# A change to a kernel

A Trainium2 kernel in raw Bass. Each change is traced through the code before it is run; then its result is given, and at the end why.

## The inputs

The reference program's inputs, by name, type and shape:

~~~text
x: float32 [6250, 256]
src: int32 [100000]
dst: int32 [100000]
edge_attr_64: float32 [100000, 64]
edge_type_6: int32 [100000]
edge_weight: float32 [100000]
node_type_3: int32 [6250]
L0_gnn_ln_g: float32 [256]
L0_gnn_ln_b: float32 [256]
L0_gnn_Wq: float32 [256, 256]
L0_gnn_bq: float32 [256]
L0_gnn_Wk: float32 [256, 256]
L0_gnn_bk: float32 [256]
L0_gnn_Wv: float32 [256, 256]
L0_gnn_bv: float32 [256]
L0_gnn_Wo: float32 [256, 256]
L0_gnn_bo: float32 [256]
L0_gnn_Wdk: float32 [256, 64]
L0_gnn_bdk: float32 [256]
L0_gnn_Wdv: float32 [256, 64]
L0_gnn_bdv: float32 [256]
L1_gnn_Wk: float32 [3, 256, 256]
L1_gnn_bk: float32 [3, 256]
L1_gnn_Wq: float32 [3, 256, 256]
L1_gnn_bq: float32 [3, 256]
L1_gnn_Wv: float32 [3, 256, 256]
L1_gnn_bv: float32 [3, 256]
L1_gnn_Wa: float32 [3, 256, 256]
L1_gnn_ba: float32 [3, 256]
L1_gnn_rel_pri: float32 [6, 4]
L1_gnn_rel_att: float32 [6, 4, 64, 64]
L1_gnn_rel_msg: float32 [6, 4, 64, 64]
L1_gnn_skip: float32 [3]
L1_gnn_ln_g: float32 [3, 256]
L1_gnn_ln_b: float32 [3, 256]
~~~

## The kernel

This version passes the check below. Parts that the changes do not touch are left out, as marked.

~~~python
from contextlib import ExitStack
import numpy as np
import concourse.bass as bass
from concourse import mybir
F32 = mybir.dt.float32
F32R = mybir.dt.float32r
BF16 = mybir.dt.bfloat16
I32 = mybir.dt.int32
ALU = mybir.AluOpType
ACT = mybir.ActivationFunctionType
AX = mybir.AxisListType.X
ds = bass.ds
P = 128
N, E, D, R = 6250, 100000, 256, 64
TYPES, RELS, HEADS = 3, 6, 4
DK = D // HEADS
HALF = D // P
EPS = 1e-5
CUTOFF = 5.0
SUB = 21
SEG = SUB * RELS
PER_GROUP = 6
GROUP = SUB * PER_GROUP
GROUPS = -(-N // GROUP)
SUBS = GROUPS * PER_GROUP
# ... lines 26 to 28 left out
PER_PART = 800
EP = P * PER_PART
REAL_PARTS = E // PER_PART
T0, T1 = 4, 3
CH0, CH1 = T0 * P, T1 * P
U = 8
BIG = 2.0 ** 100
FLOOR = -1e25
MIN_STEPS = 3
PARTS = 3
# ... lines 39 to 46 left out
    def slot(self, depth):
        return self.off % depth
    def prev(self, n=1):
        return Item(self.i, self.off - n, self.unroll)
    def count(self, lag=0, per=1, extra=0):
        if isinstance(self.i, int):
            return (self.unroll * self.i + self.off + 1 - lag) * per + extra
        return self.i * (self.unroll * per) + ((self.off + 1 - lag) * per + extra)
# ... lines 55 to 59 left out
def wait(eng, sem, item, lag=0, per=1, extra=0):
    value = item.count(lag, per, extra)
    if not (isinstance(value, int) and value <= 0):
        eng.wait_ge(sem, value)
def hold(eng, held, sem, value):
    eng.wait_ge(sem, value)
    eng.sem_inc(held, 1)
# ... lines 67 to 87 left out
def run_chunks(eng, steps, stages):
    most = max(lag for lag, _ in stages)
    for s in range(2 * U):
        for lag, f in stages:
            if s >= lag:
                f(Item(s // U, s % U - lag, U))
    with eng.Fori(2, steps) as i:
        for u in range(U):
            for lag, f in stages:
                f(Item(i, u - lag, U))
    for e in range(most):
        for lag, f in stages:
            if e < lag:
                f(Item(steps, e - lag, U))
def halves(ap):
    return ap.rearrange("(c p) n -> p c n", p=P)
def build(nc, x, rec, edge_feat_t, node_type, w0, out):
    with ExitStack() as top:
        def sem(name):
            return nc.alloc_semaphore(name=name)
        def sems(name, n):
            return [sem(f"{name}{k}") for k in range(n)]
        def keep(name, shape, dt=F32):
            return top.enter_context(nc.sbuf_tensor(name, shape, dt))
# ... lines 112 to 125 left out
        iota = keep("iota", [P, GROUP])
        eps, one, minus_big = keep("eps", [P, 1]), keep("one", [P, 1]), keep("minus_big", [P, 1])
# ... lines 128 to 132 left out
        before = nc.snapshot_sems()
# ... lines 134 to 138 left out
        c.update(w1=w1, w1_loaded=w1_loaded)
# ... lines 140 to 145 left out
def prepare(nc, c):
    sem = c["sem"]
    w0 = c["w0"]
    ROW = PER_PART // MINI
    with ExitStack() as ctx:
        def sb(name, shape, dt=F32):
            return ctx.enter_context(nc.sbuf_tensor(name, shape, dt))
        rec_in = sb("rec_in", [P, PER_PART, 4], I32)
        rec_out = sb("rec_out", [P, PER_PART, 4])
        key = sb("key", [P, PER_PART])
# ... lines 156 to 163 left out
        junk = sb("junk", [P, 2, REAL_PARTS])
# ... lines 165 to 182 left out
        zeros = sb("sort_zeros", [GROUP, GROUPS])
# ... lines 184 to 201 left out
        filled = sem("prep_filled")
# ... lines 203 to 213 left out
        with nc.Block() as block:
# ... lines 215 to 278 left out
            def _(dve):
# ... lines 280 to 321 left out
                dst, src, kind = rec_in[:, :, 1], rec_in[:, :, 0], rec_in[:, :, 2]
# ... lines 323 to 411 left out
def nodes_0(nc, c):
    sem, sems = c["sem"], c["sems"]
    w0 = c["w0"]
    UN = 4
    with ExitStack() as ctx:
        def sb(name, shape, dt=F32):
            return ctx.enter_context(nc.sbuf_tensor(name, shape, dt))
        def ps(name, shape):
            return ctx.enter_context(nc.psum_tensor(name, shape, F32))
# ... lines 421 to 454 left out
        held = sem("node0_held")
        with nc.Block() as block:
            @block.sync
            def _(sp):
# ... lines 459 to 486 left out
            def _(pool):
# ... lines 488 to 503 left out
            def _(act):
                act.wait_ge(w_loaded, 80)
                def root(a):
                    def f(it):
                        k = it.slot(4)
                        wait(act, mean_ready[a], it)
                        wait(act, shift_ready[a], it, 4)
                        act.activation(std[a][k][:], mv[a][k][:, 1:2], ACT.Sqrt,
                                       bias=c["eps"][0:GROUP, :]).then_inc(std_ready[a], 1)
                    return f
                def relu(it):
# ... lines 515 to 518 left out
                    act.activation(hs[k][:], xs[k][:], ACT.Relu, bias=shift[0][k][:],
                                   scale=rstd[0][k][:]).then_inc(h_ready, 1)
                def norm(it):
# ... lines 522 to 524 left out
                    act.activation(xn[k][:], hs[k][:], ACT.Identity, bias=shift[1][k][:],
                                   scale=rstd[1][k][:]).then_inc(xn_ready, 1)
                def affine(it):
# ... lines 528 to 530 left out
                    for j in range(HALF):
                        act.activation(xnT[k][:, j, :], xnT_p[k % 2][:, j, :], ACT.Identity, bias=beta_t[:, j:j + 1],
                                       scale=gamma_t[:, j:j + 1]).then_inc(xnT_ready, 1)
# ... lines 534 to 546 left out
            def _(dve):
# ... lines 548 to 557 left out
                    def f(it):
                        k = it.slot(4)
                        if a == 0:
                            wait_slot(dve, x_loaded, it)
                        else:
                            wait(dve, h_ready, it)
                        dve.bn_stats(stat[a][k][:], src[k][:]).then_inc(stat_ready[a], 1)
                    return f
                def moments(a):
                    def f(it):
                        k = it.slot(4)
                        wait(dve, stat_ready[a], it)
                        dve.sem_inc(held, 1)
                        wait(dve, shift_ready[a], it, 4)
                        dve.sem_inc(held, 1)
                        dve.bn_aggr(mv[a][k][:], stat[a][k][:]).then_inc(mean_ready[a], 1)
                    return f
                def inverse(a):
                    def f(it):
                        k = it.slot(4)
                        wait(dve, std_ready[a], it)
                        wait(dve, h_ready if a == 0 else xn_ready, it, 4)
                        dve.reciprocal(rstd[a][k][:], std[a][k][:]).then_inc(rstd_ready[a], 1)
                    return f
                def offset(a):
                    def f(it):
                        k = it.slot(4)
                        wait(dve, rstd_ready[a], it)
                        dve.scalar_tensor_tensor(shift[a][k][:], mv[a][k][:, 0:1], -1.0, rstd[a][k][:],
                                                 ALU.mult, ALU.mult).then_inc(shift_ready[a], 1)
# ... lines 588 to 607 left out
            def _(pe):
# ... lines 609 to 629 left out
def edges_0(nc, c):
    sem, sems = c["sem"], c["sems"]
    w0 = c["w0"]
    with ExitStack() as ctx:
        def sb(name, shape, dt=F32):
            return ctx.enter_context(nc.sbuf_tensor(name, shape, dt))
        def ps(name, shape):
            return ctx.enter_context(nc.psum_tensor(name, shape, F32))
        LAST = 96
# ... lines 639 to 642 left out
        rec = [sb(f"rec{k}", [P, T0, 4]) for k in range(U)]
        feat = [sb(f"feat{k}", [R, CH0]) for k in range(U)]
        parts = [sb(f"parts{k}", [P, CH0], F32R) for k in range(2)]
        lead = [sb(f"feat_lead{k}", [LAST + 1, CH0], F32R) for k in range(2)]
        ones = sb("edge_ones", [LAST + 1 - R, CH0])
# ... lines 648 to 650 left out
        local = [sb(f"local{k}", [P, T0]) for k in range(2)]
        hot = [sb(f"hot{k}", [P, T0, GROUP]) for k in range(4)]
        hotT = [sb(f"hotT{k}", [GROUP, T0, P], BF16) for k in range(2)]
# ... lines 654 to 661 left out
        qe_p = ps("qe_p", [P, T0, D])
        hotT_p = ps("hotT_p", [GROUP, T0, P])
        sum_p = ps("sum_p", [GROUP, 2, D])
        w_loaded, filled = sem("w_edge_loaded"), sem("edge0_filled")
# ... lines 666 to 668 left out
        local_ready, hot_ready = sem("local_ready"), sem("hot_ready")
        hotT_turned, hotT_ready = sem("hotT_turned"), sem("hotT_ready")
# ... lines 671 to 674 left out
        stored, held = sem("total_stored"), sem("edge0_held")
        LOADS = 3
        def first_of(s):
            return q_blk[s][:, PARTS * D:Q_ROW].bitcast(F32)
        with nc.Block() as block:
            @block.sync
            def _(sp):
# ... lines 682 to 685 left out
                steps = chunk_steps(sp, c["steps0"])
# ... lines 687 to 733 left out
            def _(pool):
                steps = chunk_steps(pool, c["steps0"])
                def gather(it):
# ... lines 737 to 756 left out
            def _(act):
                steps = chunk_steps(act, c["steps0"])
# ... lines 759 to 782 left out
            def _(dve):
# ... lines 784 to 799 left out
                steps = chunk_steps(dve, c["steps0"])
                def locate(it):
                    k, s = it.slot(2), it.slot(U)
                    wait_slot(dve, loaded, it, LOADS)
                    wait(dve, total_ready, it, U)
                    last = s if isinstance(it.i, int) and it.index == 0 else it.prev().slot(U)
                    dve.tensor_scalar(keep[s][:], first_of(s)[0:GROUP], first_of(last)[0:GROUP], None, ALU.is_equal)
                    wait(dve, hot_ready, it, 2)
                    dve.tensor_scalar(local[k][:], rec[s][:, :, 1], first_of(s), None,
                                      ALU.subtract).then_inc(local_ready, 1)
                def one_hot(it):
                    wait(dve, local_ready, it)
                    wait(dve, msg_summed, it, 4)
                    dve.tensor_tensor(hot[it.slot(4)][:],
                                      c["iota"][:].rearrange("p (o n) -> p o n", o=1).to_broadcast([P, T0, GROUP]),
                                      local[it.slot(2)][:].rearrange("p (t o) -> p t o", o=1).to_broadcast(
                                          [P, T0, GROUP]), ALU.is_equal).then_inc(hot_ready, 1)
                def q_times_k(it):
# ... lines 818 to 821 left out
                def scores(it):
# ... lines 823 to 838 left out
                def weights(it):
# ... lines 840 to 853 left out
            def _(pe):
                pe.wait_ge(w_ready, 1)
                steps = chunk_steps(pe, c["steps0"])
# ... lines 857 to 871 left out
                def q_of_edges(it):
# ... lines 873 to 889 left out
def nodes_1(nc, c):
    sem, sems = c["sem"], c["sems"]
    w0 = c["w0"]
    UN = 4
    KINDS = TYPES * HALF
    with ExitStack() as ctx:
        def sb(name, shape, dt=F32):
            return ctx.enter_context(nc.sbuf_tensor(name, shape, dt))
        def ps(name, shape):
            return ctx.enter_context(nc.psum_tensor(name, shape, F32))
# ... lines 900 to 902 left out
        bias = sb("b_kvq", [P, TYPES, 3 * D])
# ... lines 904 to 920 left out
        qrel = [sb(f"qrel{k}", [P, RELS * D]) for k in range(2)]
# ... lines 922 to 941 left out
        held = sem("node1_held")
        qrel_rows = c["qrel_d"].rearrange("(n r) d -> n (r d)", r=RELS)
        def rounds(eng, sem_list, it, depth, per=16):
# ... lines 945 to 949 left out
        with nc.Block() as block:
            @block.sync
            def _(sp):
# ... lines 953 to 955 left out
                def load_in(it):
                    k = it.slot(UN)
                    rows = ds(it.index * P, P)
# ... lines 959 to 961 left out
                def load_out(it):
                    k = it.slot(UN)
                    rows = ds(it.index * P, P)
# ... lines 965 to 970 left out
                def store_x(it):
                    k = it.slot(UN)
                    rows = ds(it.index * P, P)
# ... lines 974 to 983 left out
            def _(pool):
                def gather(it):
# ... lines 986 to 1013 left out
            def _(act):
# ... lines 1015 to 1033 left out
                def h_lead(it):
# ... lines 1035 to 1037 left out
                    act.copy(hT_lead[k][:], hT_p[:]).then_inc(hT_lead_ready, 1)
                def q_lead(it):
# ... lines 1040 to 1042 left out
                    act.copy(qT_lead[k][:], qT_p).then_inc(qT_lead_ready, 1)
# ... lines 1044 to 1053 left out
            def _(dve):
# ... lines 1055 to 1059 left out
                dve.tensor_tensor(w_rest[:], w_raw[:], w_lead[:], ALU.subtract).then_inc(w_ready, 1)
                dve.wait_ge(scaled, RELS * HALF)
                dve.wait_ge(w_lead_ready, 2)
                dve.tensor_tensor(a_rest[:], a_raw[:], a_lead[:], ALU.subtract).then_inc(w_ready, 1)
# ... lines 1064 to 1077 left out
                def scale(it):
# ... lines 1079 to 1085 left out
                def h_rest(it):
# ... lines 1087 to 1089 left out
                    dve.tensor_tensor(hT_rest[k][:], hT_p[:], hT_lead[k][:], ALU.subtract).then_inc(hT_split, 1)
# ... lines 1091 to 1107 left out
                def q_rest(it):
# ... lines 1109 to 1111 left out
                    dve.tensor_tensor(qT_rest[k][:], qT_p, qT_lead[k][:], ALU.subtract).then_inc(qT_split, 1)
                def rel_out(it):
# ... lines 1114 to 1116 left out
                    dve.tensor_copy(qrel[k][:, 0:2 * D], rel_p[0][:].rearrange("n r d -> n (r d)")).then_inc(rel_dve, 1)
# ... lines 1118 to 1120 left out
            def _(pe):
# ... lines 1122 to 1143 left out
                def project(it):
# ... lines 1145 to 1150 left out
                    def sum_parts(dst, cols):
                        for a in range(HALF):
                            lead, rest = hT_lead[k][:, a, :], hT_rest[k][:, a, :]
# ... lines 1154 to 1159 left out
                    sum_parts(kv_p[:], slice(0, 2 * D)).then_inc(kv_summed, 1)
                    wait(pe, qT_split, it, 1)
                    sum_parts(q_p[:, 0, :], slice(2 * D, 3 * D)).then_inc(q_summed, 1)
# ... lines 1163 to 1167 left out
                def relate(it):
# ... lines 1169 to 1172 left out
                    for pair in range(PAIRS):
                        rels = slice(2 * pair, 2 * pair + 2)
# ... lines 1175 to 1177 left out
                            pe.matmul(dst, qT_lead[k][:, a, :], a_rest[:, a, rels, :], start=False, stop=False)
                            ins = pe.matmul(dst, qT_rest[k][:, a, :], a_lead[:, a, rels, :], start=False, stop=True)
                    ins.then_inc(rel_summed, 1)
                run_stages(pe, BATCHES, ((6, turn_q), (2, out_project), (4, turn_h), (5, project), (1, turn_agg),
                                         (7, relate)), UN)
def edges_1(nc, c):
    sem, sems = c["sem"], c["sems"]
    w0 = c["w0"]
    with ExitStack() as ctx:
        def sb(name, shape, dt=F32):
# ... lines 1188 to 1211 stand in the diff
        drop = [sb(f"drop{k}", [SEG, HEADS]) for k in range(U)]
        fade = [sb(f"fade{k}", [SEG, HEADS]) for k in range(U)]
        diff = [sb(f"diff{k}", [P, T1, HEADS]) for k in range(2)]
        capped = [sb(f"capped{k}", [P, T1, HEADS]) for k in range(2)]
        wv = [sb(f"wv{k}", [P, T1, HEADS, DK + 1]) for k in range(2)]
# ... lines 1217 to 1229 stand in the diff
        top_ready, old_ready, peak_ready, drop_ready = sem("top_ready"), sem("old_ready"), sem("peak_ready"), sem("drop_ready")
        of_edge_ready, diff_ready, capped_ready = sem("peak_of_edge"), sem("diff_ready"), sem("capped_ready")
# ... lines 1232 to 1242 stand in the diff
                used = [sp.alloc_register(f"used1{k}") for k in range(U)]
                sp.reg_mov(blk, 0)
                sp.reg_mov(k_in, 0)
                def load(it):
                    k = it.slot(U)
                    b = sp.snap(blk, min_val=0, max_val=SUBS)
                    sp.reg_load((first, n), c["runs1"][0:1, ds(b, 1), :])
                    sp.reg_mul(at, k_in, CH1 // MINI)
                    sp.reg_add(at, at, first)
                    sp.reg_mul(at, at, MINI)
                    edge = sp.snap(at, min_val=0, max_val=EP - CH1)
                    sp.reg_alu(row, blk, SUBS - 1, ALU.min)
                    sub = sp.snap(row, min_val=0, max_val=SUBS - 1)
# ... lines 1256 to 1261 left out
                    sp.dma_start(qrel[k][:], c["qrel_d"][ds(sub * SEG, SEG), :]).then_inc(loaded[k], 16)
                    sp.dma_start(key[k][:], c["key_d"][:, ds(edge, CH1)].to_broadcast([SEG, CH1])
                                 ).then_inc(loaded[k], 16)
                    sp.dma_start(par[k][:], w0["par1"][ds(flag * P, P), ds(sub * 3, 3)]).then_inc(loaded[k], 16)
# ... lines 1266 to 1269 left out
                    sp.reg_alu(blk, blk, SUBS, ALU.min)
                    sp.reg_alu(done, 1, done, ALU.subtract)
                    sp.reg_mul(k_in, k_in, done)
                def store(it):
                    k = it.slot(U)
                    b = sp.snap(used[k], min_val=0, max_val=SUBS)
                    wait(sp, acc_ready, it)
                    sp.sem_inc(held, 1)
                    wait(sp, stored, it, 1, per=16)
                    sp.sem_inc(held, 1)
                    sp.dma_start(c["acc_d"][ds(b * SEG, SEG), :], acc[k][:].rearrange("s h e -> s (h e)")
                                 ).then_inc(stored, 16)
                run_chunks(sp, steps, ((0, load), (6, store)))
                sp.wait_ge(stored, Item(steps, -1, U).count(per=16))
# ... lines 1284 to 1299 stand in the diff
                    pool.sem_inc(held, 1)
                    wait(pool, wv_ready, it, U)
                    pool.sem_inc(held, 1)
                    for t in range(T1):
                        pool.indirect_dma_start(
                            kv[k][:, t, :], None, c["kv1_d"],
                            bass.IndirectOffsetOnAxis(ap=rec[k][:, t, 0:1].bitcast(I32), axis=0)
                        ).then_inc(gathered[k], 16)
                def fade_acc(it):
                    s, last = it.slot(U), it.prev().slot(U)
                    hold(pool, held, fade_ready, it.count())
                    wait(pool, acc_ready, it, 1)
# ... lines 1312 to 1348 stand in the diff
                        for h in range(HEADS):
# ... lines 1350 to 1374 stand in the diff
                    wait_slot(dve, gathered, it, T1)
                    wait(dve, score_ready, it, 2)
                    dve.tensor_tensor(qk[k][:].rearrange("p t h e -> p t (h e)"), qe_p[:, 0:T1, :], kv[s][:, :, 0:D],
                                      ALU.mult).then_inc(qk_ready, 1)
                def scores(it):
# ... lines 1380 to 1429 stand in the diff
                    wait(dve, top_ready, it, per=HEADS)
                    wait(dve, of_edge_ready, it, U)
                    dve.scalar_tensor_tensor(peak[s][:], top[s][:], FLOOR, old[s][:], ALU.max,
                                             ALU.max).then_inc(peak_ready, 1)
                def peak_drop(it):
                    s = it.slot(U)
                    wait(dve, peak_ready, it)
                    wait(dve, fade_ready, it, U)
                    dve.tensor_tensor(drop[s][:], old[s][:], peak[s][:], ALU.subtract).then_inc(drop_ready, 1)
                def below_peak(it):
                    wait(dve, of_edge_ready, it)
                    wait(dve, capped_ready, it, 2)
                    dve.tensor_tensor(diff[it.slot(2)][:], score[it.slot(4)][:], peak_p[:],
                                      ALU.subtract).then_inc(diff_ready, 1)
# ... lines 1444 to 1488 stand in the diff
                    k = it.slot(4)
# ... lines 1490 to 1496 stand in the diff
                    k, s = it.slot(2), it.slot(U)
                    wait(pe, wv_ready, it)
                    wait(pe, hot_ready, it)
                    wait(pe, acc_ready, it, 1)
                    for t in range(T1):
# ... lines 1502 to 1508 stand in the diff
    w0 = c["w0"]
    UN = 4
    KINDS = TYPES * HALF
    ROW = HEADS * (DK + 1)
    with ExitStack() as ctx:
        def sb(name, shape, dt=F32):
            return ctx.enter_context(nc.sbuf_tensor(name, shape, dt))
        def ps(name, shape):
            return ctx.enter_context(nc.psum_tensor(name, shape, F32))
# ... lines 1518 to 1533 left out
        count = [sb(f"count{k}", [P, 1]) for k in range(UN)]
# ... lines 1535 to 1565 left out
        stored, held = sems("out_stored", UN), sem("out_held")
# ... lines 1567 to 1576 left out
        with nc.Block() as block:
            @block.sync
            def _(sp):
                for dst, src in ((m_rel[:], w0["m_rel"]), (w_raw[:], w0["w_a"].rearrange("(a p) n -> p a n", p=P)),
# ... lines 1581 to 1583 left out
                    sp.dma_start(dst, src).then_inc(w_loaded, 16)
                def load_in(it):
                    k = it.slot(UN)
                    rows = ds(it.index * P, P)
                    rounds(sp, gathered, it)
                    sp.sem_inc(held, 1)
                    sp.dma_start(who_in[k][:], c["who_d"][rows, :]).then_inc(who_in_loaded[k], 16)
                def load_x(it):
                    k = it.slot(UN)
                    rows = ds(it.index * P, P)
                    wait(sp, under_ready, it, UN)
                    sp.sem_inc(held, 1)
                    sp.dma_start(x1h1[k][:], c["x1h1_d"][rows, :]).then_inc(x_loaded[k], 16)
                def load_out(it):
                    k = it.slot(UN)
                    rows = ds(it.index * P, P)
                    rounds(sp, stored, it)
                    sp.sem_inc(held, 1)
                    sp.dma_start(who_out[k][:], c["who_d"][rows, :]).then_inc(who_out_loaded[k], 16)
# ... lines 1603 to 1606 left out
            def _(pool):
                kind = pool.alloc_register("kind_pool")
                pool.wait_ge(w_ready, 2)
                def gather(it):
# ... lines 1611 to 1644 left out
            def _(act):
                act.wait_ge(w_loaded, 16 * WEIGHTS)
                act.activation(gain[:], skip[:], ACT.Sigmoid).then_inc(gain_ready, 1)
                def mean_out(it):
                    k = it.slot(2)
                    wait(act, tT_summed, it, 2)
                    for pair in range(PAIRS):
                        act.wait_ge(meanT_turned, it.count(1, PAIRS, pair + 1))
                        act.copy(meanT[k][:, 2 * pair:2 * pair + 2], meanT_p[pair][:]).then_inc(meanT_ready, 1)
# ... lines 1654 to 1663 left out
                def norm(it):
# ... lines 1665 to 1667 left out
                    act.activation(normed[k][:], mixed[k][:], ACT.Identity, bias=shift[k][:],
                                   scale=rstd_here[k][:]).then_inc(normed_ready, 1)
                run_stages(act, BATCHES, ((2, mean_out), (5, norm), (3, sum_out), (4, root)), UN)
            @block.vector
            def _(dve):
# ... lines 1673 to 1691 left out
                def inverses(it):
# ... lines 1693 to 1698 left out
                    dve.tensor_reduce(count[s][:], here[k][:], AX, ALU.add).then_inc(count_ready, 1)
                def means(it):
# ... lines 1701 to 1703 left out
                    wait(dve, meanT_turned, it, 2, per=PAIRS)
                    dve.tensor_tensor(mean[k][:].rearrange("n r (h e) -> n (r h) e", e=DK), of_heads(s)[:, :, 0:DK],
                                      inv[k][:].rearrange("n (m o) -> n m o", o=1).to_broadcast(
                                          [P, RELS * HEADS, DK]), ALU.mult).then_inc(mean_ready, 1)
                def at_least_one(it):
# ... lines 1709 to 1712 left out
                    dve.tensor_scalar(most[k][:], count[k][:], 1.0, None, ALU.max).then_inc(most_ready, 1)
# ... lines 1714 to 1717 left out
                    dve.tensor_scalar(absent[k][:], count[k][:], 0.5, None, ALU.is_lt).then_inc(present_ready, 1)
# ... lines 1719 to 1772 left out
                def scale(it):
# ... lines 1774 to 1793 left out
            def _(pe):
# ... lines 1795 to 1797 left out
                def turn(it):
                    k = it.slot(2)
                    wait(pe, mean_ready, it)
                    for pair in range(PAIRS):
                        if not (isinstance(it.i, int) and it.index == 0):
                            pe.wait_ge(meanT_ready, it.count(2, PAIRS, pair + 1))
# ... lines 1804 to 1808 left out
                def relate(it):
                    k = it.slot(2)
                    wait(pe, meanT_ready, it, per=PAIRS)
# ... lines 1812 to 1827 left out
def device_arrays(a):
    def f(name):
        return np.ascontiguousarray(a[name])
    def padded(v, n, fill=0):
        out = np.full((n,) + v.shape[1:], fill, v.dtype)
        out[:v.shape[0]] = v
        return out
    rec = np.empty((EP, 4), np.int32)
    rec[:, 0] = padded(f("src").astype(np.int32, copy=False), EP)
    rec[:, 1] = padded(f("dst").astype(np.int32, copy=False), EP, RELS * N)
    rec[:, 2] = padded(f("edge_type_6").astype(np.int32, copy=False), EP)
    rec[:, 3] = padded(f("edge_weight"), EP).view(np.int32)
    a_rel, m_rel = np.zeros((P, HALF, RELS, P), np.float32), np.zeros((P, RELS, HALF, P), np.float32)
    prior = np.empty((P, HALF, RELS), np.float32)
    for h in range(HEADS):
        rows = slice(h % 2 * DK, h % 2 * DK + DK)
        for r in range(RELS):
            a_rel[rows, h // 2, r, rows] = f("L1_gnn_rel_att")[r, h].T
# ... lines 1846 to 1852 stand in the diff
    for h in range(HEADS):
        spread_head[:, h, h, :] = 1.0
    return {
        "x": padded(f("x"), NP),
        "rec": rec,
        "edge_feat_t": np.ascontiguousarray(padded(f("edge_attr_64"), EP).T),
        "node_type": padded(f("node_type_3").astype(np.int32, copy=False), NP)[None, :],
        "w_qkv": np.concatenate([f("L0_gnn_Wq").T, f("L0_gnn_Wk").T, f("L0_gnn_Wv").T], 1),
        "b_qkv": np.concatenate([f("L0_gnn_bq"), f("L0_gnn_bk"), f("L0_gnn_bv")])[None, :],
        "b_o": f("L0_gnn_bo")[None, :],
        "gamma_t": np.ascontiguousarray(f("L0_gnn_ln_g").reshape(HALF, P).T),
        "beta_t": np.ascontiguousarray(f("L0_gnn_ln_b").reshape(HALF, P).T),
        "w_edge": np.concatenate([f("L0_gnn_Wdk").T, f("L0_gnn_Wdv").T], 1),
        "b_edge": np.concatenate([f("L0_gnn_bdk"), f("L0_gnn_bdv")])[None, :],
# ... lines 1867 to 1900 left out
~~~

## The check

Each version is built for the chip and then run in the instruction-level simulator with its race detector on. The run must end, and the outputs must be finite and agree with the reference within bounds. A version can fail by a data race, a semaphore race, a deadlock, NaN or inf, wrong values, a read of memory that it has not written, or a refusal by the build. The simulator fills memory that was never written with NaN and refuses most reads of bytes that still belong to an earlier tile.

## Change 1, to the kernel above

~~~diff
--- before.py
+++ after.py
@@ -1188,24 +1188,26 @@
             return ctx.enter_context(nc.sbuf_tensor(name, shape, dt))
         def ps(name, shape, dt=F32):
             return ctx.enter_context(nc.psum_tensor(name, shape, dt))
-        spread_head = sb("spread_head", [HEADS * PARTS, HEADS, SEG], BF16)
+        LANE = 32
+        spread_head = sb("spread_head", [T1 * LANE, HEADS, SEG], BF16)
+        zeros = sb("edge1_zeros", [P, T1, HEADS])
         identity = sb("ident_bf16", [P, P], BF16)
+        WARM = 6
+        ones = sb("warm_ones", [P, D], BF16)
         rec = [sb(f"rec1{k}", [P, T1, 4]) for k in range(U)]
         key = [sb(f"key{k}", [SEG, CH1]) for k in range(U)]
         qrel = [sb(f"qrel1{k}", [SEG, D]) for k in range(U)]
         par = [sb(f"par1{k}", [P, 3]) for k in range(U)]
         kv = [sb(f"kv1c{k}", [P, T1, 2 * D]) for k in range(U)]
-        dist = [sb(f"dist{k}", [SEG, CH1]) for k in range(2)]
-        mask = [sb(f"mask{k}", [SEG, CH1]) for k in range(4)]
-        local = [sb(f"local1{k}", [P, T1]) for k in range(2)]
+        far = [sb(f"far{k}", [SEG, T1, P]) for k in range(4)]
         hot = [sb(f"hot1{k}", [P, T1, SEG]) for k in range(U)]
-        hotT = [sb(f"hotT1{k}", [SEG, CH1]) for k in range(4)]
+        hotT = [sb(f"hotT1{k}", [SEG, T1, P]) for k in range(4)]
         qk = [sb(f"qk1{k}", [P, T1, HEADS, DK]) for k in range(2)]
         score = [sb(f"score{k}", [P, T1, HEADS]) for k in range(4)]
-        rest = [[sb(f"score_rest{k}{j}", [P, T1, HEADS]) for j in range(PARTS - 1)] for k in range(2)]
-        parts = [sb(f"score_parts{k}", [P, T1, PARTS, HEADS], BF16) for k in range(2)]
-        partsT = [sb(f"score_partsT{k}", [PARTS * HEADS, CH1], BF16) for k in range(2)]
-        junk = [sb(f"masked_scores{k}", [SEG, HEADS, CH1]) for k in range(2)]
+        rest = [sb(f"score_rest{k}", [P, T1, HEADS]) for k in range(2)]
+        parts = [sb(f"score_parts{k}", [P, T1, LANE], BF16) for k in range(2)]
+        partsT = [sb(f"score_partsT{k}", [T1 * LANE, P], BF16) for k in range(2)]
+        junk = [sb(f"masked_scores{k}", [SEG, HEADS, T1, P]) for k in range(2)]
         top = [sb(f"top{k}", [SEG, HEADS]) for k in range(U)]
         old = [sb(f"old{k}", [SEG, HEADS]) for k in range(U)]
         peak = [sb(f"peak{k}", [SEG, HEADS]) for k in range(U)]
@@ -1217,13 +1219,13 @@
         faded = [sb(f"faded{k}", [SEG, HEADS, DK + 1]) for k in range(2)]
         acc = [sb(f"acc{k}", [SEG, HEADS, DK + 1]) for k in range(U)]
         qe_p = ps("qe1_p", [P, 4, D])
-        score_p = ps("score_p", [SEG, HEADS, CH1])
-        partsT_p = ps("partsT_p", [PARTS * HEADS, CH1], BF16)
+        score_p = ps("score_p", [SEG, T1, HEADS, P])
+        partsT_p = ps("partsT_p", [T1 * LANE, P], BF16)
         peak_p = ps("peak_p", [P, T1, HEADS])
         sum_p = ps("sum1_p", [SEG, HEADS, DK + 1])
         const_loaded, filled = sem("edge1_consts"), sem("edge1_filled")
         loaded, gathered = sems("edge1_loaded", U), sems("kv1_gathered", U)
-        dist_ready, mask_ready, local_ready, hot_ready, hotT_ready = sem("dist1"), sem("mask1"), sem("local1"), sem("hot1"), sem("hotT1")
+        far_ready, hot_ready, hotT_ready = sem("far1"), sem("hot1"), sem("hotT1")
         qe_ready, qk_ready, score_ready = sem("qe1"), sem("qk1"), sem("score1")
         split_ready = sem("score_split")
         partsT_turned, partsT_ready, spread_ready = sem("partsT_turned"), sem("partsT_ready"), sem("score_spread")
@@ -1232,11 +1234,13 @@
         weight_ready, fade_ready, wv_ready = sem("weight1"), sem("fade_ready"), sem("wv_ready")
         summed, faded_ready, acc_ready = sem("wv_summed"), sem("faded_ready"), sem("acc_ready")
         stored, held = sem("acc_stored"), sem("edge1_held")
-        LOADS = 4
+        LOADS, FILLS = 4, U + 5
         with nc.Block() as block:
             @block.sync
             def _(sp):
-                sp.dma_start(spread_head[:], w0["spread_head"]).then_inc(const_loaded, 16)
+                for t in range(T1):
+                    sp.dma_start(spread_head[t * LANE:t * LANE + PARTS * HEADS, :, :],
+                                 w0["spread_head"]).then_inc(const_loaded, 16)
                 steps = chunk_steps(sp, c["steps1"])
                 blk, k_in, first, n, at, row, later, done = (sp.alloc_register(name + "1") for name in (
                     "blk", "k_in", "first", "n", "at", "row", "later", "done"))
@@ -1284,16 +1288,8 @@
                 sp.sem_inc(held, 1)
             @block.gpsimd
             def _(pool):
-                pool.wait_ge(filled, U + 1)
+                pool.wait_ge(filled, FILLS)
                 steps = chunk_steps(pool, c["steps1"])
-                def one_hot(it):
-                    hold(pool, held, local_ready, it.count())
-                    wait(pool, summed, it, U)
-                    pool.sem_inc(held, 1)
-                    for t in range(T1):
-                        ins = pool.tensor_scalar(hot[it.slot(U)][:, t, :], c["iota"][:],
-                                                 local[it.slot(2)][:, t:t + 1], None, ALU.is_equal)
-                    ins.then_inc(hot_ready, 1)
                 def gather(it):
                     k = it.slot(U)
                     wait_slot(pool, loaded, it, LOADS)
@@ -1312,37 +1308,45 @@
                     pool.sem_inc(held, 1)
                     pool.tensor_tensor(faded[it.slot(2)][:], acc[last][:], fade[s][:].rearrange(
                         "s (h o) -> s h o", o=1).to_broadcast([SEG, HEADS, DK + 1]), ALU.mult).then_inc(faded_ready, 1)
-                run_chunks(pool, steps, ((5, fade_acc), (1, one_hot), (0, gather)))
+                def part(k, j):
+                    return parts[k][:, :, j * HEADS:(j + 1) * HEADS]
+                def split_scores(it):
+                    k, n = it.slot(2), it.slot(4)
+                    hold(pool, held, score_ready, it.count())
+                    wait(pool, partsT_turned, it, 2)
+                    pool.sem_inc(held, 1)
+                    pool.tensor_copy(part(k, 0), score[n][:]).then_inc(split_ready, 1)
+                    pool.wait_ge(split_ready, it.count(1, 4, 1))
+                    pool.sem_inc(held, 1)
+                    pool.tensor_tensor(rest[k][:], score[n][:], part(k, 0), ALU.subtract).then_inc(split_ready, 1)
+                    hold(pool, held, split_ready, it.count(1, 4, 2))
+                    pool.tensor_copy(part(k, 1), rest[k][:]).then_inc(split_ready, 1)
+                    pool.wait_ge(split_ready, it.count(1, 4, 3))
+                    pool.sem_inc(held, 1)
+                    pool.tensor_tensor(part(k, 2), rest[k][:], part(k, 1), ALU.subtract).then_inc(split_ready, 1)
+                run_chunks(pool, steps, ((5, fade_acc), (2, split_scores), (0, gather)))
             @block.scalar
             def _(act):
                 steps = chunk_steps(act, c["steps1"])
                 def distances(it):
-                    s = it.slot(U)
+                    s, k = it.slot(U), it.slot(4)
                     wait_slot(act, loaded, it, LOADS)
-                    wait(act, hotT_ready, it, 2)
-                    act.activation(dist[it.slot(2)][:].rearrange("s (t p) -> s t p", p=P),
-                                   key[s][:].rearrange("s (p t) -> s t p", t=T1), ACT.Abs,
-                                   bias=par[s][0:SEG, 0:1]).then_inc(dist_ready, 1)
+                    wait(act, top_ready, it, 4, per=HEADS)
+                    act.activation(far[k][:], key[s][:].rearrange("s (p t) -> s t p", t=T1), ACT.Abs,
+                                   bias=par[s][0:SEG, 0:1], scale=BIG).then_inc(far_ready, 1)
                 def transposed_hot(it):
-                    wait(act, dist_ready, it)
+                    k = it.slot(4)
+                    wait(act, far_ready, it)
                     wait(act, of_edge_ready, it, 4)
-                    wait(act, mask_ready, it, 4)
-                    act.activation(hotT[it.slot(4)][:], dist[it.slot(2)][:], ACT.Relu, bias=c["one"][0:SEG, :],
-                                   scale=-1.0).then_inc(hotT_ready, 1)
-                def masks(it):
-                    k = it.slot(4)
-                    wait(act, hotT_ready, it)
-                    wait(act, top_ready, it, 4, per=HEADS)
-                    act.activation(mask[k][:], hotT[k][:], ACT.Identity, bias=c["minus_big"][0:SEG, :],
-                                   scale=BIG).then_inc(mask_ready, 1)
+                    act.activation(hotT[k][:], far[k][:], ACT.Relu, bias=c["one"][0:SEG, :],
+                                   scale=-1.0 / BIG).then_inc(hotT_ready, 1)
                 def weights(it):
-                    k, s = it.slot(2), it.slot(U)
+                    k = it.slot(2)
                     wait(act, capped_ready, it)
                     wait(act, summed, it, 2)
                     act.activation(wv[k][:, :, :, DK], capped[k][:], ACT.Exp).then_inc(weight_ready, 1)
-                    wait(act, drop_ready, it)
-                    wait(act, faded_ready, it, U)
-                    act.activation(fade[s][:], drop[s][:], ACT.Exp).then_inc(fade_ready, 1)
+                def weigh(it):
+                    k, s = it.slot(2), it.slot(U)
                     wait(act, weight_ready, it)
                     wait_slot(act, gathered, it, T1)
                     for t in range(T1):
@@ -1350,25 +1354,37 @@
                             ins = act.activation(wv[k][:, t, h, 0:DK], kv[s][:, t, D + h * DK:D + (h + 1) * DK],
                                                  ACT.Copy, scale=wv[k][:, t, h, DK:DK + 1])
                     ins.then_inc(wv_ready, 1)
+                def fades(it):
+                    s = it.slot(U)
+                    wait(act, drop_ready, it)
+                    wait(act, faded_ready, it, U)
+                    act.activation(fade[s][:], drop[s][:], ACT.Exp).then_inc(fade_ready, 1)
                 def partsT_out(it):
                     wait(act, partsT_turned, it)
                     wait(act, spread_ready, it, 2)
                     act.copy(partsT[it.slot(2)][:], partsT_p[:]).then_inc(partsT_ready, 1)
-                run_chunks(act, steps, ((1, transposed_hot), (2, masks), (0, distances), (4, weights), (2, partsT_out)))
+                run_chunks(act, steps, ((4, weights), (4, weigh), (2, partsT_out), (0, distances), (0, transposed_hot),
+                                        (4, fades)))
             @block.vector
             def _(dve):
                 for k in range(U):
                     dve.memset(peak[k][:], 0.0)
                     dve.memset(acc[k][:], 0.0).then_inc(filled, 1)
+                dve.memset(zeros[:], 0.0).then_inc(filled, 1)
+                for k in range(2):
+                    dve.memset(parts[k][:], 0.0).then_inc(filled, 1)
+                dve.memset(ones[:], 1.0).then_inc(filled, 1)
                 dve.tensor_copy(identity[:], c["ident"][:]).then_inc(filled, 1)
-                dve.wait_ge(filled, U + 1)
+                dve.wait_ge(filled, FILLS)
                 steps = chunk_steps(dve, c["steps1"])
-                def locate(it):
+                def one_hot(it):
                     s = it.slot(U)
                     wait_slot(dve, loaded, it, LOADS)
-                    wait(dve, hot_ready, it, 2)
-                    dve.tensor_scalar(local[it.slot(2)][:], rec[s][:, :, 2], par[s][:, 1:2], None,
-                                      ALU.subtract).then_inc(local_ready, 1)
+                    wait(dve, summed, it, U)
+                    dve.scalar_tensor_tensor(hot[s][:],
+                                             c["iota"][:].rearrange("p (o n) -> p o n", o=1).to_broadcast([P, T1, SEG]),
+                                             par[s][:, 1:2], rec[s][:, :, 2:3].to_broadcast([P, T1, SEG]),
+                                             ALU.add, ALU.is_equal).then_inc(hot_ready, 1)
                 def q_times_k(it):
                     k, s = it.slot(2), it.slot(U)
                     wait(dve, qe_ready, it)
@@ -1380,50 +1396,25 @@
                     wait(dve, qk_ready, it)
                     wait(dve, diff_ready, it, 4)
                     dve.tensor_reduce(score[it.slot(4)][:], qk[it.slot(2)][:], AX, ALU.add).then_inc(score_ready, 1)
-                def lead_part(j):
-                    def f(it):
-                        k = it.slot(2)
-                        if j == 0:
-                            wait(dve, score_ready, it)
-                            wait(dve, partsT_turned, it, 2)
-                        else:
-                            dve.wait_ge(split_ready, it.count(1, 4, 2 * j))
-                        src = score[it.slot(4)] if j == 0 else rest[k][j - 1]
-                        dve.tensor_copy(parts[k][:, :, j, :], src[:]).then_inc(split_ready, 1)
-                    return f
-                def rest_part(j):
-                    def f(it):
-                        k = it.slot(2)
-                        dve.wait_ge(split_ready, it.count(1, 4, 2 * j + 1))
-                        src = score[it.slot(4)] if j == 0 else rest[k][j - 1]
-                        if j == 0:
-                            dve.tensor_tensor(rest[k][0][:], src[:], parts[k][:, :, j, :],
-                                              ALU.subtract).then_inc(split_ready, 1)
-                        else:
-                            dve.tensor_tensor(parts[k][:, :, j + 1, :], src[:], parts[k][:, :, j, :],
-                                              ALU.subtract).then_inc(split_ready, 1)
-                    return f
-                def maxima(h):
-                    def f(it):
-                        k, s = it.slot(2), it.slot(U)
-                        if h == 0:
-                            wait(dve, spread_ready, it)
-                            dve.sem_inc(held, 1)
-                            wait(dve, mask_ready, it)
-                            dve.sem_inc(held, 1)
-                            wait(dve, top_ready, it, 2, per=HEADS)
-                            dve.sem_inc(held, 1)
-                            wait(dve, peak_ready, it, U)
-                            dve.sem_inc(held, 1)
-                        dve.tensor_tensor_reduce(junk[k][:, h, :], score_p[:, h, :], mask[it.slot(4)][:], 1.0, -BIG,
-                                                 ALU.add, ALU.max, top[s][:, h:h + 1]).then_inc(top_ready, 1)
-                    return f
+                def maxima(it):
+                    k, s = it.slot(2), it.slot(U)
+                    wait(dve, spread_ready, it)
+                    dve.sem_inc(held, 1)
+                    wait(dve, far_ready, it)
+                    dve.sem_inc(held, 1)
+                    wait(dve, top_ready, it, 2, per=HEADS)
+                    dve.sem_inc(held, 1)
+                    wait(dve, peak_ready, it, U)
+                    dve.sem_inc(held, 1)
+                    for h in range(HEADS):
+                        dve.tensor_tensor_reduce(junk[k][:, h], score_p[:, :, h, :], far[it.slot(4)][:], 1.0, -BIG,
+                                                 ALU.subtract, ALU.max, top[s][:, h:h + 1]).then_inc(top_ready, 1)
                 def old_peak(it):
                     s = it.slot(U)
                     wait(dve, drop_ready, it, U)
                     wait(dve, peak_ready, it, 1)
-                    dve.tensor_scalar(old[s][:], peak[it.prev().slot(U)][:], par[s][0:SEG, 2:3], None,
-                                      ALU.add).then_inc(old_ready, 1)
+                    dve.tensor_tensor(old[s][:], peak[it.prev().slot(U)][:],
+                                      par[s][0:SEG, 2:3].to_broadcast([SEG, HEADS]), ALU.add).then_inc(old_ready, 1)
                 def new_peak(it):
                     s = it.slot(U)
                     wait(dve, old_ready, it)
@@ -1444,45 +1435,44 @@
                 def cap(it):
                     wait(dve, diff_ready, it)
                     wait(dve, weight_ready, it, 2)
-                    dve.tensor_scalar(capped[it.slot(2)][:], diff[it.slot(2)][:], 0.0, None,
+                    dve.tensor_tensor(capped[it.slot(2)][:], diff[it.slot(2)][:], zeros[:],
                                       ALU.min).then_inc(capped_ready, 1)
                 def add_acc(it):
                     wait(dve, summed, it)
                     wait(dve, faded_ready, it)
                     wait(dve, stored, it, U, per=16)
                     dve.tensor_tensor(acc[it.slot(U)][:], faded[it.slot(2)][:], sum_p[:], ALU.add).then_inc(acc_ready, 1)
-                run_chunks(dve, steps, ((2, q_times_k), (4, below_peak), (2, scores), (4, cap), (0, locate),
-                                        (3, maxima(0)), (2, lead_part(0)), (3, maxima(1)), (2, rest_part(0)),
-                                        (3, maxima(2)), (2, lead_part(1)), (3, maxima(3)), (2, rest_part(1)),
-                                        (3, old_peak), (5, add_acc), (3, new_peak), (3, peak_drop)))
+                run_chunks(dve, steps, ((2, q_times_k), (3, old_peak), (4, below_peak), (2, scores), (4, cap),
+                                        (3, maxima), (5, add_acc), (3, new_peak), (0, one_hot), (3, peak_drop)))
             @block.tensor
             def _(pe):
-                pe.wait_ge(const_loaded, 16)
-                pe.wait_ge(filled, U + 1)
+                pe.wait_ge(const_loaded, 16 * T1)
+                pe.wait_ge(filled, FILLS)
                 steps = chunk_steps(pe, c["steps1"])
                 def q_of_edges(it):
                     k, s = it.slot(4), it.slot(U)
                     wait(pe, hotT_ready, it)
                     wait(pe, qk_ready, it, 1)
                     for t in range(T1):
-                        ins = pe.matmul(qe_p[:, t, :], hotT[k][:, t * P:(t + 1) * P], qrel[s][:], start=True, stop=True)
+                        ins = pe.matmul(qe_p[:, t, :], hotT[k][:, t, :], qrel[s][:], start=True, stop=True)
                     ins.then_inc(qe_ready, 1)
+                def keep_warm(it):
+                    for _ in range(WARM):
+                        pe.matmul(qe_p[:, T1, :], identity[:], ones[:], start=True, stop=True)
                 def turn_parts(it):
                     k = it.slot(2)
                     wait(pe, split_ready, it, per=4)
                     wait(pe, partsT_ready, it, 1)
-                    for t in range(T1):
-                        ins = pe.transpose(partsT_p[:, t * P:(t + 1) * P],
-                                           parts[k][:, t].rearrange("p j h -> p (j h)"), identity[:])
-                    ins.then_inc(partsT_turned, 1)
+                    pe.transpose(partsT_p[:], parts[k][:].rearrange("p t c -> p (t c)"),
+                                 identity[:]).then_inc(partsT_turned, 1)
                 def spread(it):
                     k = it.slot(2)
                     wait(pe, partsT_ready, it)
                     wait(pe, top_ready, it, 1, per=HEADS)
                     for h in range(HEADS):
                         for t in range(T1):
-                            cols = slice(t * P, (t + 1) * P)
-                            ins = pe.matmul(score_p[:, h, cols], spread_head[:, h, :], partsT[k][:, cols],
+                            rows = slice(t * LANE, t * LANE + PARTS * HEADS)
+                            ins = pe.matmul(score_p[:, t, h, :], spread_head[rows, h, :], partsT[k][rows, :],
                                             start=True, stop=True)
                     ins.then_inc(spread_ready, 1)
                 def peaks_of_edges(it):
@@ -1490,7 +1480,7 @@
                     wait(pe, peak_ready, it)
                     wait(pe, diff_ready, it, 1)
                     for t in range(T1):
-                        ins = pe.matmul(peak_p[:, t, :], hotT[k][:, t * P:(t + 1) * P], peak[it.slot(U)][:],
+                        ins = pe.matmul(peak_p[:, t, :], hotT[k][:, t, :], peak[it.slot(U)][:],
                                         start=True, stop=True)
                     ins.then_inc(of_edge_ready, 1)
                 def sum_values(it):
@@ -1502,7 +1492,7 @@
                         ins = pe.matmul(sum_p[:], hot[s][:, t, :], wv[k][:, t].rearrange("p h e -> p (h e)"),
                                         start=t == 0, stop=t == T1 - 1)
                     ins.then_inc(summed, 1)
-                run_chunks(pe, steps, ((5, sum_values), (1, q_of_edges), (2, turn_parts), (3, peaks_of_edges),
+                run_chunks(pe, steps, ((5, sum_values), (1, q_of_edges), (0, keep_warm), (2, turn_parts), (3, peaks_of_edges),
                                        (2, spread)))
 def nodes_out(nc, c):
     sem, sems = c["sem"], c["sems"]
@@ -1846,7 +1836,7 @@
             m_rel[rows, r, h // 2, rows] = f("L1_gnn_rel_msg")[r, h]
             prior[rows, h // 2, r] = f("L1_gnn_rel_pri")[r, h]
     par1 = np.zeros((2, P, SUBS, 3), np.float32)
-    par1[:, :, :, 0] = -(np.arange(P)[:, None] + SEG * np.arange(SUBS))
+    par1[:, :, :, 0] = -BIG * (np.arange(P)[:, None] + SEG * np.arange(SUBS))
     par1[:, :, :, 1] = SEG * np.arange(SUBS)
     par1[0, :, :, 2] = -BIG
     spread_head = np.zeros((PARTS, HEADS, HEADS, SEG), np.float32)
~~~

### Trace

1. Hunks in order.
 - Allocations: `spread_head` grows to 96 rows. `zeros`, `ones`, `far` (4 slots) and a 32-lane `parts` arrive; `dist`, `mask` and `local` go.
 - PSUM: `score_p` becomes [SEG, T1, HEADS, P] and `partsT_p` [96, P] BF16; `qe_p` stays [P, 4, D].
 - Semaphores: `far_ready` replaces three; `FILLS = U + 5`.
 - sync: three loads of `spread_head`.
 - pool: `one_hot` leaves, `split_scores` enters at lag 2.
 - ACT: `distances` yields a scaled `far`, `masks` goes, `weights` splits into three stages, new order.
 - DVE: new fills, `one_hot` in one instruction, `maxima` in one stage, new order.
 - PE: `keep_warm` at lag 0 writes `qe_p[:, T1, :]`; one transpose per item; `spread` works on row groups.
 - Host: `par1[..., 0]` is scaled by BIG.

2. Fill count. U increments come from `acc`, 1 from `zeros`, 2 from `parts`, 1 from `ones`, 1 from `identity`: U + 5. Pool, DVE and PE all wait for `FILLS`. `const_loaded` reaches 48 after three DMAs and PE waits for `16 * T1` = 48. Both agree.

3. Is any lane of `parts` unwritten when the transpose reads all 96 columns? `dve.memset(parts[k][:], 0.0)` covers lanes 12 to 31 of each group; lanes 0 to 11 are rewritten by `split_scores`. `spread` reads rows 0–11, 32–43 and 64–75 of both `spread_head` and `partsT`, exactly the rows that the three DMAs fill. No NaN enters there.

4. `spread` and banks. `score_p` has 3·4·128·4 = 6144 bytes, and one t takes 4·128·4 = 2048, one bank if the tensor starts on a bank. Row group t = 0, 1, 2 starts at partition 0, 32, 64, so each row tile writes its own bank. The Trainium skill's PSUM page bars different row tiles from one bank at one time; this layout keeps to that. Each output is 128 columns with `start=True` and `stop=True`, so nothing accumulates across a cleared bit.

5. Values. `far` = |BIG·key − BIG·seg| = BIG·d for integer d, exact since BIG is a power of two. d stays below 2^18, so `far` stays below 2^118, finite. `hotT` = relu(1 − d): 1 at d = 0, else 0. `maxima` takes score − 0 on a match and about −BIG elsewhere, with start −BIG; the old mask gave the same peak. `one_hot` tests iota + par[1] == rec[2], integers below 2^24, equal to the old test of rec − par against iota. `min` with `zeros` and the broadcast add in `old_peak` keep their values.

6. `far` slots. For item 4, `distances` writes slot 0 after `top_ready` ≥ (4+1−4)·4 = 4, so the four reads of item 0 are over. The ACT read of item 0 by `transposed_hot` led to `hotT_ready`, `qe_ready`, score, spread and then top, so it is over as well. `maxima` waits for `far_ready`.

7. `split_scores`. For item 0 the waits are `split_ready` 1, 2, 3 and PE waits for 4; for item 1 they are 5, 6, 7 and 8. Every increment comes from pool, in a chain. The `parts` slot is reused after `partsT_turned` of two items before. `rest` is last read before that turn. `score` slot 0 is overwritten by item 4 after `diff_ready` of item 0, which follows the split by way of spread, peak and `peak_p`. Pool touches SBUF only.

8. Deadlock? Take step s. DVE `q_times_k(s-2)` needs PE's step s−1. `maxima(s-3)` needs `spread(s-3)` of PE step s−1, which needs `partsT_out(s-3)` of ACT step s−1; before that ACT runs `weights(s-5)`, needing `cap(s-5)` of DVE step s−1, placed ahead of what follows. `peaks_of_edges(s-4)` of PE step s−1 needs `new_peak(s-4)` of DVE step s−1. `add_acc(s-5)` needs `sum_values(s-5)`, first in PE step s, and `fade_acc(s-5)`, fed by `fades(s-5)` of ACT step s−1, whose `peak_drop(s-5)` is DVE step s−2. `split_scores(s-2)` needs `scores(s-2)` of DVE step s, ahead of `maxima`. PE's `q_of_edges(s-1)` needs `q_times_k(s-2)` of DVE step s, whose wait on PE is for earlier PE work. No cycle is found.

9. `weigh` reads the column written by `weights` after waiting for `weight_ready`; `wv` is freed by `summed` two items back. `fade` slots are held by `faded_ready` with U. `hot` slot reuse waits for `summed` eight items back. These all hold.

10. `keep_warm`: `pe.matmul(qe_p[:, T1, :], identity[:], ones[:], start=True, stop=True)`, six times, with no wait and no increment. Operands are legal: bf16, 128×128 and 128×256, filled before `FILLS`. Which bank? One index of `qe_p` is 256·4 = 1024 bytes. Indices 0 and 1 take the first 2 KiB; indices 2 and 3 take the second. T1 = 3, so the warm matmuls write the second half of the bank that holds `qe_p[:, 2, :]`. The tensor is 4 KiB; its base must leave each 1024-byte output inside a bank, and a natural bank-aligned base gives this pairing.

11. Who reads that bank? DVE: `dve.tensor_tensor(qk..., qe_p[:, 0:T1, :], kv...)`, after `wait(dve, qe_ready, it)`. PE order within a step is `sum_values`, `q_of_edges`, `keep_warm`. At s = 1: `q_of_edges(0)` increments `qe_ready` to 1 on its last matmul, then `keep_warm(1)` issues six matmuls at once. DVE's `q_times_k(0)` stands at its step 2, needing only `qe_ready` ≥ 1 plus `gathered`. Nothing on DVE's path waits for the warm matmuls.

12. Does a later wait order them by chance? In a middle step s, `q_of_edges(s-1)` waits for `qk_ready` of s−2, so the previous read is over before `keep_warm(s)`. The next read, `q_times_k(s-1)`, needs `qe_ready` of s−1 alone, which is raised before `keep_warm(s)`. DVE's step s waits on `summed(s-5)`, which is also ahead of it on PE. So the read and the six writes are unordered on every trip. Bytes differ, but the PSUM page states that a TensorE write and a VectorE read in one bank and quadrant collide whatever the columns. Both touch all four quadrants.

13. Remaining: SBUF shrinks, since `mask` becomes `far` and both `dist` tiles go. The prefix of `spread_head` in `w0` is unseen, but its 12-row form is what the old load used.

14. Weighing. Values, fills, slots and waits otherwise hold. The one fault is the unsynchronised `keep_warm` write into the bank of `qe_p[:, 2, :]` beside DVE's read, present from the first items on. The forecast is a PSUM bank conflict reported as a race; the doubt is whether overlap in the run is close enough, or judged by bank, for the detector to report it.

Verdict before the run: it fails with a data race (chance of passing: 27 in 100).

### Result

The version failed with a data race.

~~~text
PsumBankConflict: PSUM bank conflict (core 0): DVE READ(qe1_p) and the earlier PE WRITE(qe1_p) both use PSUM bank 1, partitions 0-31, and nothing orders them: the earlier instruction is PE instruction #8399 and engine DVE is only synchronized with PE instructions through #8393.
Prior Instruction I-14476 :  PE Matmult out=[dt.float32@qe1_p_set+768:[[1024, 128], [1, 256]]] in=[dt.bfloat16@warm_ones_set:[[256, 128], [1, 256]], dt.bfloat16@ident_bf16_set:[[128, 128], [1, 128]]] start_tensor_calc=True stop_tensor_calc=True tile_size=(128, 128) tile_position=(0, 0) 
Current Instruction I-13374 : DVE TensorTensor wait:S[kv1_gathered0]>=48 out=[dt.float32@qk10_set:[[768, 128], [1, 768]]] in=[dt.float32@qe1_p_set:[[1024, 128], [1, 768]], dt.float32@kv1c0_set:[[1536, 128], [512, 3], [1, 256]]] op=AluOpType.mult  update:S[qk1]++1
~~~

## Trying a fix

Steps 10 to 12 found this. DVE is synchronized through PE #8393, likely the last matmul of `q_of_edges`; #8399 is then the sixth warm matmul. Left in this bank, `keep_warm` can have `qk_ready` before it and the `qe_ready` increment after it; the other PSUM banks are taken.

~~~diff
--- before.py
+++ after.py
@@ -1458,4 +1458,5 @@
                     ins.then_inc(qe_ready, 1)
                 def keep_warm(it):
+                    wait(pe, qk_ready, it, 2)
                     for _ in range(WARM):
                         pe.matmul(qe_p[:, T1, :], identity[:], ones[:], start=True, stop=True)
@@ -1493,5 +1494,5 @@
                                         start=t == 0, stop=t == T1 - 1)
                     ins.then_inc(summed, 1)
-                run_chunks(pe, steps, ((5, sum_values), (1, q_of_edges), (0, keep_warm), (2, turn_parts), (3, peaks_of_edges),
+                run_chunks(pe, steps, ((5, sum_values), (0, keep_warm), (1, q_of_edges), (2, turn_parts), (3, peaks_of_edges),
                                        (2, spread)))
 def nodes_out(nc, c):
~~~

At step s the new wait asks for `qk_ready` ≥ s − 1, the count `q_of_edges(s-1)` already asks for, so it adds no new dependency to the cycle check. The earlier DVE read then precedes the warm writes, and the next read follows `qe_ready`, raised after them. The first matmuls of `q_of_edges` overwrite with `start=True`. The remaining risk is a second fault elsewhere in this large change, such as in the left-out load waits. Chance of passing: 84 in 100.

The patched version passed the check.

The run confirms the order around `keep_warm`: no bank conflict is left and the check passes; the patched version was not run on a chip. The patch cures the fault and keeps all six matmuls. It gives up their overlap with DVE's read and puts them ahead of the next `qe_ready`. Keeping the old stage order with `wait(pe, qk_ready, it, 1)` is another place, untested. "Likely" rests on no left-out line.

## Why change 1 failed

The rule is the message's and the Trainium skill's PSUM page's: a TensorE write and a VectorE read in one bank and quadrant at the same time collide even at disjoint columns. Before the change nothing wrote `qe_p[:, T1, :]`. The only PE writes to that bank were those of `q_of_edges`, held between its `qk_ready` wait and its `qe_ready` increment. By that page a run on a chip would go wrong where they overlap: status 1004 and mostly wrong read data (not run).

The trace in hindsight. The forecast was right. Steps 10 and 11 decided it: the shared bank, then `qe_ready` raised before the warm matmuls.

Step 12 is false at "unordered on every trip": the epilogue runs `q_of_edges` for the last item but no `keep_warm`, so that item's read follows every warm write. Also in step 12, "needs `qe_ready` of s−1 alone" omits the waits on `gathered` and `score_ready`, neither of which orders the warm matmuls.

Step 5 is false at "about −BIG elsewhere": the value is about −BIG·d. Its integer d rests on left-out `key` lines.

The result settles step 10's shared bank (bank 1) and step 14's doubt: the detector judges by bank, partitions and order. The patched version passed with the rest of the change in place.

To carry over. When matmuls are added, even ones whose result is discarded, find the PSUM bank and the 32-partition quadrants of their output, and every other engine's access to that bank in those quadrants. Check that a semaphore orders the two, even where the columns are disjoint.
